# A change to a kernel

A Trainium2 kernel in raw Bass. Each change is traced through the code before it is run; then its result is given, and at the end why.

## The inputs

From the reference program:

~~~python
kernel_name = 'mk_gnn_resnorm_d1_gnn_r32_26100f'
_drawn_inputs = setup_inputs
def setup_inputs(seed: int=0):
    np.random.seed(seed)
    _w = jnp.asarray
    def _rec_inputs():
        import jax
        import jax.numpy as jnp
        _gk = jax.random.key(seed)
        x = -0.000202 + 1 * jax.random.normal(jax.random.fold_in(_gk, 1), (3125, 64), jnp.float32)
        _s = jax.random.randint(jax.random.fold_in(_gk, 2), (50000,), 0, 3125, jnp.int32)
        _d = jax.random.randint(jax.random.fold_in(_gk, 3), (50000,), 0, 3125, jnp.int32)
        _loop = jnp.arange(3125, dtype=jnp.int32)
        src = jnp.concatenate([_s, _d, _loop])
        dst = jnp.concatenate([_d, _s, _loop])
        _o = jnp.argsort(dst, stable=True)
        src = src[_o]
        dst = dst[_o]
        edge_attr_32 = -5.16925e-05 + 1.00005 * jax.random.normal(jax.random.fold_in(_gk, 12), (103125, 32), jnp.float32)
        return (x, src, dst, edge_attr_32)
    x, src, dst, edge_attr_32 = _rec_inputs()
    def _L0_gnn_setup():
        import jax, jax.numpy as jnp
        import numpy as np
        N_NODES = 3125
        N_EDGES = 100000
        EDGE_OUT = 32
        HID = 128
        NODE_OUT = 64
        N_GRAPHS = 16
        key = jax.random.key(seed)
        ks = jax.random.split(key, 9)
        x = jax.random.normal(ks[0], (N_NODES, 64), dtype=jnp.float32)
        edge_index = jax.random.randint(ks[1], (2, N_EDGES), 0, N_NODES, dtype=jnp.int64)
        edge_attr = jax.random.normal(ks[2], (N_EDGES, EDGE_OUT), dtype=jnp.float32)
        u = jax.random.normal(ks[3], (N_GRAPHS, 1), dtype=jnp.float32)
        batch = jnp.sort(jax.random.randint(ks[4], (N_NODES,), 0, N_GRAPHS, dtype=jnp.int64))
        d_in = 3 * EDGE_OUT + 1
        W1 = jax.random.normal(ks[5], (d_in, HID), dtype=jnp.float32) / np.sqrt(d_in)
        b1 = jnp.zeros((HID,), dtype=jnp.float32)
        W2 = jax.random.normal(ks[6], (HID, NODE_OUT), dtype=jnp.float32) / np.sqrt(HID)
        b2 = jnp.zeros((NODE_OUT,), dtype=jnp.float32)
        return {'x': x, 'edge_index': edge_index, 'edge_attr': edge_attr, 'u': u, 'batch': batch, 'W1': W1, 'b1': b1, 'W2': W2, 'b2': b2}
    _L0_gnn_all = _L0_gnn_setup()
    _L0_gnn_in = {k: v for k, v in _L0_gnn_all.items() if k in ('u', 'W1', 'b1', 'W2', 'b2')}
    del _L0_gnn_all
    return {'x': x, 'src': src, 'dst': dst, 'edge_attr_32': edge_attr_32, 'L0_gnn_u': _L0_gnn_in['u'], 'L0_gnn_W1': _L0_gnn_in['W1'], 'L0_gnn_b1': _L0_gnn_in['b1'], 'L0_gnn_W2': _L0_gnn_in['W2'], 'L0_gnn_b2': _L0_gnn_in['b2']}
def setup_inputs(seed=0):
    import zlib
    import numpy as np
    out = dict(_drawn_inputs(seed))
    spreads = {'L0_gnn_b1': (0.0, 0.278), 'L0_gnn_b2': (0.0, 0.1)}
    factors = {'L0_gnn_u': 2.897}
    for name, (base, spread) in spreads.items():
        noise = np.random.default_rng([zlib.crc32(name.encode()), seed]).standard_normal(out[name].shape)
        drawn = base * np.exp(spread * noise) if base else spread * noise
        out[name] = jnp.asarray(drawn.astype(out[name].dtype))
    for name, factor in factors.items():
        out[name] = (out[name] * factor).astype(out[name].dtype)
    return out
~~~

## The kernel

This version passes the check below. Parts that the changes do not touch are left out, as marked.

~~~python
import concourse.bass as bass
from concourse import mybir
from contextlib import ExitStack
F32 = mybir.dt.float32
BF16 = mybir.dt.bfloat16
F16 = mybir.dt.float16
I32 = mybir.dt.int32
U32 = mybir.dt.uint32
ALU = mybir.AluOpType
ACT = mybir.ActivationFunctionType
AX = mybir.AxisListType
P = 128
N_NODES = 3125
N_EDGES = 103125
FE = 32
FN = 64
FR = 2 * FE
HID = 128
LO = 33
HI = P - LO
BT = 8
GB = 10
HALF = GB // 2
GT = GB * BT
N_GROUPS = N_EDGES // (P * GT)
N_BATCH = N_GROUPS * GB
MAIN = N_GROUPS * GT
REST = N_EDGES - P * MAIN
REST_T = REST // P
TAIL = REST - P * REST_T
# ... lines 31 to 37 stand in the diff
NODE_J = N_NODES // NODE_P
CHUNK = 134
FMAX = 3.4028234663852886e38
ROUND = 12582912.0
EPS = 1e-5
RING_J = 5
FIRST_GROUP = [sum(PARTS[:s]) for s in range(NP_ + 1)]
M = [PARTS[s] * GT + (RT if s == NP_ - 1 else 0) for s in range(NP_)]
CHUNKS = []
for _m in M:
    _n = -(-_m // CHUNK)
    _step = -(-_m // _n)
# ... lines 50 to 64 stand in the diff
    ends_d = [nc.dram_tensor(f"ends_{s}", [HI * LO], F32, kind="Internal").ap() for s in range(NP_)]
    counts_d = [nc.dram_tensor(f"counts_{s}", [HI * LO], F32, kind="Internal").ap() for s in range(NP_)]
    def by_partition(a):
        return a.rearrange("(p n) -> p n", p=NODE_P)
    with ExitStack() as ctx:
        def sb(name, shape, dt=F32):
            return ctx.enter_context(nc.sbuf_tensor(name, shape, dt))
        def bank(name, dt=F32):
            return ctx.enter_context(nc.psum_tensor(name, [P, 512 if dt == F32 else 1024], dt))
        def sem(name):
            return ctx.enter_context(nc.semaphore(name))
# ... lines 76 to 81 left out
        row_f = sb("row_f", [P, 1])
# ... lines 83 to 86 left out
        before = sb("before", [P, P], BF16)
# ... lines 88 to 104 left out
        runs = sb("runs", [P, 2, LO, SLOT])
# ... lines 106 to 111 left out
        place = sb("place", [P, GB, BT], U32)
# ... lines 113 to 115 left out
        has_n = sb("has_n", [NODE_P, NP_, NODE_J])
        cap_n = sb("cap_n", [NODE_P, NP_, NODE_J])
# ... lines 118 to 120 left out
        at_n = sb("at_n", [NODE_P, NP_, NODE_J], U32)
        head_p = sb("head_p", [NODE_P, RING_J, P], BF16)
        head_c = sb("head_c", [NODE_P, RING_J, MMAX], BF16)
        same = sb("same", [P, MMAX])
        cap = sb("cap", [P, MMAX])
# ... lines 126 to 131 stand in the diff
        xs = sb("xs", [P, 2, CHUNK, FE])
        rs = sb("rs", [P, 2, CHUNK, FR])
        last = sb("last", [P, FR])
        tails = sb("tails", [FR, P])
# ... lines 136 to 139 left out
        carry = sb("carry", [P, FR])
        mended = sb("mended", [P, NP_, FR])
        got = sb("got", [NODE_P, 2, NODE_J, FR])
        feat = sb("feat", [NODE_P, NODE_J, 3 * FE])
        cnt_all = sb("cnt_all", [NODE_P, NODE_J])
        cnt_1 = sb("cnt_1", [NODE_P, NODE_J])
        inv = sb("inv", [NODE_P, NODE_J])
        has_all = sb("has_all", [NODE_P, NODE_J])
# ... lines 148 to 150 left out
        b1_s = sb("b1_s", [HID, 1])
        bias1 = sb("bias1", [HID, 1])
        w2_s = sb("w2_s", [HID, FN])
        b2_s = sb("b2_s", [1, FN])
# ... lines 155 to 160 stand in the diff
        y = rs[0:NODE_P, 0, 0:NODE_J, :]
        sq = rs[0:NODE_P, 0, NODE_J:2 * NODE_J, :]
        o_s = rs[0:NODE_P, 0, 2 * NODE_J:3 * NODE_J, :]
        mean = sb("mean", [NODE_P, NODE_J])
        var = sb("var", [NODE_P, NODE_J])
        std = sb("std", [NODE_P, NODE_J])
        rstd = sb("rstd", [NODE_P, NODE_J])
        hot_tp = [bank(f"hot_tp{k}", BF16) for k in range(2)]
        match = [bank(f"match{k}") for k in range(2)]
        steps_p = bank("steps_p")
        entry_p = bank("entry_p")
        hist_p = bank("hist_p")
        misc_p = bank("misc_p")
# ... lines 174 to 178 left out
        x_loaded = sem("x_loaded")
        dve_step = sem("dve_step")
# ... lines 181 to 196 left out
        picked_ready = sem("picked_ready")
# ... lines 198 to 209 left out
        rs_out = [sem(f"rs_out{k}") for k in range(2)]
# ... lines 211 to 213 left out
        carry_tr = sem("carry_tr")
        carry_ready = sem("carry_ready")
# ... lines 216 to 222 stand in the diff
        ft_p = sem("ft_p")
        ft_ready = sem("ft_ready")
        h_p = sem("h_p")
        h_ready = sem("h_ready")
# ... lines 227 to 232 stand in the diff
            return [p for p in PLAN if p[0] == kind]
        def batches(s):
            return FIRST_GROUP[s] * GB, FIRST_GROUP[s + 1] * GB, s == NP_ - 1
        class Steps:
            def __init__(self):
                self.n = 0
            def inc(self, ins):
                ins.then_inc(dve_step, 1)
                self.n = self.n + 1
            def wait(self, eng):
                eng.wait_ge(dve_step, self.n)
        block = ctx.enter_context(nc.Block())
        @block.sync
        def _(sp):
            sp.dma_start(key_i[:, 0:MAIN], src[0:P * MAIN].rearrange("(p t) -> p t", p=P)).then_inc(key_loaded, 16)
            sp.dma_start(key_i[:, MAIN:MAIN + REST_T],
                         src[P * MAIN:N_EDGES - TAIL].rearrange("(p t) -> p t", p=P)).then_inc(key_loaded, 16)
            sp.wait_ge(made, 1)
# ... lines 251 to 253 left out
            def load_rows(g):
                for h in range(2):
                    if not (isinstance(g, int) and g == 0):
                        sp.wait_ge(scattered, g * GB - GB + HALF * h + HALF)
# ... lines 258 to 264 left out
            sp.dma_start(b1_s[:, :], b1.rearrange("(p a) -> p a", a=1)).then_inc(w_loaded, 16)
            sp.dma_start(w2_s[:, :], w2).then_inc(w_loaded, 16)
            sp.dma_start(b2_s[:, :], b2.rearrange("(a n) -> a n", a=1)).then_inc(w_loaded, 16)
            sp.dma_start(x_s[:, :, :].rearrange("p a b -> p (a b)"),
                         x.rearrange("(p j) f -> p (j f)", p=NODE_P)).then_inc(x_loaded, 16)
            def load_chunk(s, c):
                k = FIRST_CHUNK[s] + c
                if c == 0:
                    sp.wait_ge(scattered, batches(s)[1] + (s == NP_ - 1))
                    if s == NP_ - 1:
                        sp.wait_ge(pad_out, 16)
                if k >= 2:
                    sp.wait_ge(scanned, k - 1)
                a, b = CHUNKS[s][c]
                sp.dma_start(xs[:, k % 2, 0:b - a, :].rearrange("p a b -> p (a b)"),
                             sorted_d[s].rearrange("(p m) f -> p (m f)", p=P)[:, a * FE:b * FE]).then_inc(xs_in[k % 2], 16)
            for s in range(NP_):
# ... lines 282 to 287 left out
                if s == NP_ - 1:
                    sp.wait_ge(scattered, N_BATCH - GB + 1)
                    sp.dma_start(rows[:, 0, 0:REST_T, :].rearrange("p a b -> p (a b)"),
                                 edges[P * MAIN:N_EDGES - TAIL, :].rearrange("(p t) f -> p (t f)", p=P)).then_inc(rest_in, 16)
# ... lines 292 to 300 stand in the diff
            pool.iota(diff[:, :], pattern=[[1, P]], base=0, channel_multiplier=-1).then_inc(made, 1)
            pool.iota(ramp_i[:, :], pattern=[[1, 512]], base=0, channel_multiplier=0).then_inc(made, 1)
            pool.iota(row0[:, :], pattern=[[0, 1]], base=0, channel_multiplier=1).then_inc(made, 1)
            pool.iota(slot_i[:, :], pattern=[[0, LO], [1, SLOT]], base=0, channel_multiplier=0).then_inc(made, 1)
            def scatter_tile(s, slot, t, n, par):
                pool.indirect_dma_start(
                    out=sorted_d[s], out_offset=bass.IndirectOffsetOnAxis(ap=place[0:n, slot, t:t + 1], axis=0),
                    in_=rows[0:n, slot, t, :], in_offset=None).then_inc(scat[par], 16)
            def retire(b, par, only=None):
                pool.wait_ge(scat[par], (b - par) * (8 * BT) + 16 * BT if only is None else only)
                pool.sem_inc(scattered, 1)
            def scatter_group(s, g, at_start=False):
                for k in range(GB):
                    b = g * GB + k
                    pool.wait_ge(place_ready, b + 1)
                    if k % HALF == 0:
                        pool.wait_ge(rows_in[k // HALF], g * 16 + 16)
# ... lines 318 to 322 left out
            def mend_rows(s):
                k0, k1 = FIRST_CHUNK[s], FIRST_CHUNK[s + 1]
                pool.wait_ge(carry_ready, s + 1)
                for par in range(2):
                    n = len([k for k in range(k1) if k % 2 == par])
                    if n:
                        pool.wait_ge(rs_out[par], 16 * n)
# ... lines 330 to 336 stand in the diff
                    in_=mended[:, s, :], in_offset=None).then_inc(mend_out, 16)
            def fetch_nodes(s):
                pool.wait_ge(mend_out, 16 * (s + 1))
                if s >= 2:
                    pool.wait_ge(got_used, s - 1)
# ... lines 342 to 355 stand in the diff
                    pool.wait_ge(rest_in, 32)
                    for t in range(RT):
                        scatter_tile(NP_ - 1, 0, t, P if t < REST_T else TAIL, 0)
                    retire(N_BATCH - 1, 1)
# ... lines 360 to 367 stand in the diff
            def copy_batch(b, par, nt=BT):
                act.wait_ge(step_cnt, b + 1)
                if not (isinstance(b, int) and b < 2):
                    act.wait_ge(parts_ready, b - 1)
                nc.scalar.copy(steps[0:HI, par, :, 1:1 + nt],
                               steps_p[0:HI, 0:LO * BT].rearrange("p (l t) -> p l t", t=BT)[:, :, 0:nt]).then_inc(steps_ready, 1)
# ... lines 374 to 388 left out
            for step in PLAN:
                if step[0] == "count":
                    s = step[1]
                    act.wait_ge(table_ready, s + 1)
                    act.dma_start(ends_d[s].rearrange("(p n) -> p n", p=HI), ends[0:HI, :]).then_inc(table_out, 16)
                    act.dma_start(counts_d[s].rearrange("(p n) -> p n", p=HI), hist[0:HI, :]).then_inc(table_out, 16)
                elif step[0] == "load":
                    s = step[1]
                    act.wait_ge(table_out, 32 * (s + 1))
                    act.dma_start(end_n[:, s, :], by_partition(ends_d[s][0:N_NODES])).then_inc(table_in, 16)
                    act.dma_start(cnt_n[:, s, :], by_partition(counts_d[s][0:N_NODES])).then_inc(table_in, 16)
                elif step[0] == "place":
                    if not started:
                        started = True
                        copy_batch(0, 0)
                    def pair(b0, short_next=False):
# ... lines 405 to 412 stand in the diff
                    with act.Fori(first_b, last_b - 2 * short, 2) as b:
                        pair(b)
                    if short:
# ... lines 416 to 418 left out
                elif step[0] == "scan":
# ... lines 420 to 423 left out
                    act.dma_start(scanned_d[s].rearrange("(p m) f -> p (m f)", p=P)[:, a * FR:b * FR],
                                  rs[:, k % 2, 0:b - a, :].rearrange("p a b -> p (a b)")).then_inc(rs_out[k % 2], 16)
                elif step[0] == "carry" and step[1] == 0:
                    act.wait_ge(const_ready, 1)
                    act.dma_start(sorted_d[NP_ - 1][P * M[NP_ - 1] - PAD:P * M[NP_ - 1], :],
                                  ramp32[0:PAD, 0:FE]).then_inc(pad_out, 16)
# ... lines 430 to 444 stand in the diff
                pe.wait_ge(c_hot, a + 1)
                for t in range(nt):
                    ins = nc.tensor.matmul(hist_p[0:HI, 0:LO], hot_c[:, par, t, 0:HI], hot_c[:, par, t, HI:P],
# ... lines 448 to 484 left out
            for step in PLAN:
                if step[0] == "count":
                    s = step[1]
                    a0, a1, short = batches(s)
# ... lines 489 to 506 left out
                    if s == NP_ - 1:
                        pe.wait_ge(w_loaded, 96)
                        pe.wait_ge(table_ready, NP_)
                        nc.tensor.matmul(hist_p[:, 200:201], w1_u[:, :], u_s[:, :], start=True, stop=True).then_inc(bias_p, 1)
                        nc.tensor.matmul(hist_p[0:NODE_P, 128:128 + FN], one_row[:, 0:NODE_P], b2_s[:, :],
                                         start=True, stop=True).then_inc(bias_p, 1)
                elif step[0] == "place":
                    if not started:
                        started = True
                        turn_batch(0, 0)
                    def pair(b0, short_next=False):
# ... lines 518 to 525 stand in the diff
                    with pe.Fori(first_b, last_b - 2 * short, 2) as b:
                        pair(b)
                    if short:
# ... lines 529 to 543 left out
                elif step[0] == "carry":
# ... lines 545 to 551 left out
                    pe.wait_ge(carried_ready, s + 1)
                    nc.tensor.transpose(misc_p[:, 3 * P:3 * P + FR], carried[:, :], ident[0:FR, 0:FR]).then_inc(carry_tr, 1)
# ... lines 554 to 574 stand in the diff
                    nc.tensor.matmul(match[q % 2][:, 0:n], w1_s[:, :], ft[:, q % 2, 0:n],
                                     start=True, stop=True).then_inc(h_p, 1)
                if k >= 2:
                    q = k - 2
# ... lines 579 to 585 stand in the diff
                                               start=True, stop=True)
                    ins.then_inc(y_p, 1)
        @block.vector
        def _(dve):
# ... lines 590 to 596 left out
            def count_batch(a, par, nt=BT):
                if not (isinstance(a, int) and a < 2):
                    dve.wait_ge(c_used, a - 1)
                one_hots(hot_c[:, par, :, :], a * BT, nt).then_inc(c_hot, 1)
            def hot_batch(b, par, nt=BT):
                if not (isinstance(b, int) and b < 2):
                    dve.wait_ge(hot_tr, b - 1)
                    dve.wait_ge(picked_ready, b - 1)
                one_hots(hot[:, par, :, :], b * BT, nt).then_inc(hot_ready, 1)
            BSTEPS = 4
            def place_batch(b, par, slot, n0, nt=BT, nxt=BT, ring_used=True):
                dve.wait_ge(steps_ready, b + 1)
                dve.wait_ge(dve_step, n0)
                v.tensor_copy(steps[0:HI, par, :, 0], runs[0:HI, 1 - par, :, SLOT - 1]).then_inc(dve_step, 1)
                dve.wait_ge(dve_step, n0 + 1)
                flat = lambda a: a[0:HI, par, :, :].rearrange("p a b -> p (a b)")
                v.tensor_tensor_scan(flat(runs), keep[0:HI, :], flat(steps), 0.0, ALU.mult, ALU.add).then_inc(dve_step, 1)
                dve.wait_ge(dve_step, n0 + 2)
                if not (isinstance(b, int) and b < 2):
                    dve.wait_ge(entry_ready, b - 1)
                v.tensor_copy(flat(part1), flat(runs)).then_inc(dve_step, 1)
                dve.wait_ge(dve_step, n0 + 3)
                v.tensor_tensor(flat(part2), flat(runs), flat(part1), ALU.subtract).then_inc(parts_ready, 1)
                if nxt:
                    hot_batch(b + 1, 1 - par, nxt)
                dve.wait_ge(entry_ready, b + 1)
                v.tensor_tensor(picked[:, 0:nt, :], entry_p[:, 0:nt * LO].rearrange("p (t l) -> p t l", l=LO),
                                hot[:, par, 0:nt, HI:P], ALU.mult).then_inc(picked_ready, 1)
                dve.wait_ge(picked_ready, b + 1)
                v.tensor_reduce(base[:, 0:nt], picked[:, 0:nt, :], AX.X, ALU.add).then_inc(dve_step, 1)
                dve.wait_ge(dve_step, n0 + 4)
                dve.wait_ge(rank_ready, b * 2 + 2)
                if ring_used:
                    dve.wait_ge(scattered, b - GB + 1)
                v.tensor_tensor(place[:, slot, 0:nt], base[:, 0:nt], rank[:, par, 0:nt], ALU.add).then_inc(place_ready, 1)
# ... lines 632 to 644 left out
            v.memset(runs[:, :, :, :], 0.0)
# ... lines 646 to 651 stand in the diff
            st.wait(dve)
            st.inc(v.tensor_scalar(hi_f[:, :], key_f[:, :], 1.0 / LO, 0.5 / LO - 0.5, ALU.mult, ALU.add))
            st.wait(dve)
            st.inc(v.tensor_scalar(hi_f[:, :], hi_f[:, :], ROUND, ROUND, ALU.add, ALU.subtract))
            st.wait(dve)
            v.tensor_copy(hi_b[:, :], hi_f[:, :])
            st.inc(v.scalar_tensor_tensor(lo_b[:, :], hi_f[:, :], -float(LO), key_f[:, :], ALU.mult, ALU.add))
            st.wait(dve)
            started = False
            rings = 0
            for step in PLAN:
                if step[0] == "count":
                    s = step[1]
                    a0, a1, short = batches(s)
# ... lines 666 to 680 left out
                    st.wait(dve)
                    st.inc(v.tensor_tensor_scan(incl[0:HI, :], ones_lo[0:HI, :], hist[0:HI, :], 0.0, ALU.mult, ALU.add))
                    st.wait(dve)
                    st.inc(v.tensor_copy(tot1[0:HI, :], incl[0:HI, LO - 1:LO]))
                    st.wait(dve)
                    v.tensor_tensor(tot2[0:HI, :], incl[0:HI, LO - 1:LO], tot1[0:HI, :], ALU.subtract).then_inc(hist_read, 1)
                    dve.wait_ge(offs_ready, s + 1)
                    st.inc(v.tensor_scalar(ends[0:HI, :], incl[0:HI, :], hist_p[0:HI, 64:65], None, ALU.add))
                    st.wait(dve)
                    v.tensor_tensor(starts[0:HI, s, :], ends[0:HI, :], hist[0:HI, :], ALU.subtract).then_inc(table_ready, 1)
                    dve.wait_ge(table_ready, s + 1)
                elif step[0] == "place":
# ... lines 693 to 725 stand in the diff
                elif step[0] == "heads":
# ... lines 727 to 732 left out
                    st.wait(dve)
                    st.inc(v.tensor_scalar(hp_n[:, :], beg_n[:, :], 1.0 / M[s], 0.5 / M[s] - 0.5, ALU.mult, ALU.add))
                    st.inc(v.tensor_scalar(cap_n[:, s, :], has_n[:, s, :], 2.0, 1.0, ALU.mult, ALU.subtract))
                    st.wait(dve)
                    st.inc(v.tensor_scalar(hp_n[:, :], hp_n[:, :], ROUND, ROUND, ALU.add, ALU.subtract))
                    st.inc(v.tensor_scalar(cap_n[:, s, :], cap_n[:, s, :], FMAX, None, ALU.mult))
                    st.wait(dve)
                    st.inc(v.scalar_tensor_tensor(hc_n[:, :], hp_n[:, :], -float(M[s]), beg_n[:, :], ALU.mult, ALU.add))
                    st.wait(dve)
                    st.inc(v.scalar_tensor_tensor(hp_n[:, :], has_n[:, s, :], -2.0 * P, hp_n[:, :], ALU.mult, ALU.add))
                    st.wait(dve)
                    st.inc(v.tensor_scalar(hp_n[:, :], hp_n[:, :], 2.0 * P, None, ALU.add))
                    st.wait(dve)
# ... lines 746 to 759 left out
                    st.wait(dve)
# ... lines 761 to 763 left out
                    st.wait(dve)
                    st.inc(v.tensor_reduce(first[:, :], far[:, 1:m], AX.X, ALU.min))
                    st.inc(v.tensor_scalar(cap[:, 0:m], same[:, 0:m], 2.0, 1.0, ALU.mult, ALU.subtract))
                    st.wait(dve)
                    st.inc(v.tensor_scalar(cap[:, 0:m], cap[:, 0:m], FMAX, None, ALU.mult))
# ... lines 769 to 775 stand in the diff
                    st.wait(dve)
                    st.inc(v.tensor_scalar(mend_at[:, s:s + 1], mend_f[:, :], -1.0, None, ALU.add))
                    st.wait(dve)
                elif step[0] == "scan":
# ... lines 780 to 784 left out
                    if k >= 2:
                        dve.wait_ge(rs_out[k % 2], 16 * (k // 2))
# ... lines 787 to 797 left out
                elif step[0] == "carry":
# ... lines 799 to 807 left out
                    st.wait(dve)
                    mx = slice(FE, FR)
                    for t in (link_a, link_b):
                        st.inc(v.tensor_scalar(t[mx, :], t[mx, :], 2.0, 1.0, ALU.mult, ALU.subtract))
                        st.wait(dve)
                        st.inc(v.tensor_scalar(t[mx, :], t[mx, :], FMAX, None, ALU.mult))
                        st.wait(dve)
# ... lines 815 to 818 left out
                    st.wait(dve)
# ... lines 820 to 822 left out
                    v.tensor_copy(carry[:, :], misc_p[:, 3 * P:3 * P + FR]).then_inc(carry_ready, 1)
                elif step[0] == "mend":
# ... lines 825 to 827 left out
                    v.tensor_tensor(mended[:, s, 0:FE], mended[:, s, 0:FE], carry[:, 0:FE], ALU.add)
# ... lines 829 to 835 stand in the diff
                    m_sum = a_sum if s == 0 else g[:, :, 0:FE]
                    m_max = a_max if s == 0 else g[:, :, FE:FR]
                    ins = v.tensor_tensor(m_sum, g[:, :, 0:FE], has_n[:, s, :].unsqueeze(2).to_broadcast(shape), ALU.mult)
# ... lines 839 to 841 left out
                    if s:
                        st.inc(ins)
                        st.wait(dve)
                        v.tensor_tensor(a_sum, a_sum, m_sum, ALU.add)
                        ins = v.tensor_tensor(a_max, a_max, m_max, ALU.max)
# ... lines 847 to 902 stand in the diff
    import concourse.bacc as _bacc
# ... lines 904 to 915 left out
~~~

## The check

Each version is built for the chip and then run in the instruction-level simulator with its race detector on. The run must end, and the outputs must be finite and agree with the reference within bounds. A version can fail by a data race, a semaphore race, a deadlock, NaN or inf, wrong values, a read of memory that it has not written, or a refusal by the build. The simulator fills memory that was never written with NaN and refuses most reads of bytes that still belong to an earlier tile.

## Change 1, to the kernel above

~~~diff
--- before.py
+++ after.py
@@ -31,7 +31,7 @@
 RT = REST_T + (TAIL > 0)
 TILES = MAIN + RT
 PAD = P * RT - REST
-PARTS = [1, 5, 4]
+PARTS = [2, 5, 3]
 NP_ = len(PARTS)
 SLOT = BT + 1
 NODE_P = 125
@@ -50,15 +50,18 @@
     CHUNKS.append([(c * _step, min((c + 1) * _step, _m)) for c in range(_n)])
 FIRST_CHUNK = [sum(len(c) for c in CHUNKS[:s]) for s in range(NP_ + 1)]
 MMAX = max(M)
-PLAN = [("count", 0), ("place", 0, 1), ("count", 1), ("load", 0), ("place", 1, 2),
-        ("heads", 0), ("scan", 0, 0), ("carry", 0), ("place", 2, 3), ("mend", 0),
-        ("load", 1), ("place", 3, 4), ("fetched", 0), ("count", 2), ("place", 4, 6), ("place", 6, 7),
-        ("heads", 1), ("scan", 1, 0), ("scan", 1, 1), ("scan", 1, 2), ("carry", 1),
-        ("place", 7, 8), ("load", 2), ("place", 8, 9), ("mend", 1), ("place", 9, 10), ("rest",), ("fetched", 1),
-        ("heads", 2), ("scan", 2, 0), ("scan", 2, 1), ("scan", 2, 2), ("carry", 2), ("mend", 2), ("fetched", 2)]
-POOL_PLAN = [("scatter", 0, 1), ("scatter", 1, 2), ("mend", 0), ("scatter", 2, 3), ("fetch", 0),
-             ("scatter", 3, 6), ("scatter", 6, 8), ("mend", 1), ("scatter", 8, 9), ("fetch", 1),
-             ("scatter", 9, 10), ("rest",), ("mend", 2), ("fetch", 2)]
+PLAN = [("count", 0), ("place", 0, 10), ("count", 1), ("load", 0), ("place", 10, 15),
+        ("heads", 0), ("scan", 0, 0), ("scan", 0, 1), ("carry", 0), ("place", 15, 20), ("mend", 0),
+        ("load", 1), ("place", 20, 30), ("count", 2), ("place", 30, 35), ("place", 35, 40),
+        ("heads", 1), ("scan", 1, 0), ("place", 40, 42), ("scan", 1, 1), ("place", 42, 45),
+        ("scan", 1, 2), ("carry", 1), ("place", 45, 46), ("load", 2), ("place", 46, 47), ("mend", 1),
+        ("place", 47, 50), ("rest",), ("heads", 2), ("scan", 2, 0), ("fetched", 0), ("scan", 2, 1), ("carry", 2),
+        ("fetched", 1), ("mend", 2)]
+POOL_PLAN = [("scatter", 0, 2), ("scatter", 2, 3), ("mend", 0), ("scatter", 3, 4), ("put", 0),
+             ("scatter", 4, 7), ("scatter", 7, 9), ("mend", 1), ("scatter", 9, 10),
+             ("rest",), ("put", 1), ("fetch", 0), ("fetch", 1), ("mend", 2), ("put", 2), ("fetch", 2)]
+for _s, _c in enumerate(CHUNKS):
+    assert [p[2] for p in PLAN if p[:2] == ("scan", _s)] == list(range(len(_c)))
 def gnn_kernel(nc, x, src, edges, u, w1, b1, w2, b2, out):
     sorted_d = [nc.dram_tensor(f"sorted_{s}", [P * M[s], FE], F32, kind="Internal").ap() for s in range(NP_)]
     scanned_d = [nc.dram_tensor(f"scanned_{s}", [P * M[s], FR], F32, kind="Internal").ap() for s in range(NP_)]
@@ -126,6 +129,7 @@
         far = sb("far", [P, MMAX])
         first = sb("first", [P, 1])
         mend_f = sb("mend_f", [P, 1])
+        limit = sb("limit", [P, NP_])
         mend_at = sb("mend_at", [P, NP_], U32)
         whole = sb("whole", [P, 1])
         links = sb("links", [P, 2, FR], BF16)
@@ -155,6 +159,7 @@
         one_row = sb("one_row", [1, P])
         x_s = sb("x_s", [NODE_P, NODE_J, FN])
         COLS = 4 * NODE_P
+        NB = -(-NODE_J // 4)
         blocks = [(j, min(j + 4, NODE_J)) for j in range(0, NODE_J, 4)]
         ft = xs[:, :, :, :].rearrange("p a b c -> p (a b c)")[0:3 * FE, 0:2 * COLS].rearrange("p (a b) -> p a b", a=2)
         ht = xs[:, :, :, :].rearrange("p a b c -> p (a b c)")[:, 2 * COLS:4 * COLS].rearrange("p (a b) -> p a b", a=2)
@@ -216,7 +221,8 @@
         mend_in = sem("mend_in")
         mend_done = sem("mend_done")
         mend_out = sem("mend_out")
-        fetch_in = sem("fetch_in")
+        fetch_in = [sem(f"fetch_in{s}") for s in range(NP_ - 1)]
+        fetch_last = [sem(f"fetch_last{k}") for k in range(len(range(0, NODE_J, 4)))]
         got_used = sem("got_used")
         bias_p = sem("bias_p")
         feat_ready = sem("feat_ready")
@@ -227,6 +233,8 @@
         y_p = sem("y_p")
         var_ready = sem("var_ready")
         std_ready = sem("std_ready")
+        centred = sem("centred")
+        sq_ready = sem("sq_ready")
         o_ready = sem("o_ready")
         out_done = sem("out_done")
         def runs_of(kind):
@@ -292,9 +300,12 @@
                     sp.dma_start(rows[0:TAIL, 0, REST_T, :], edges[N_EDGES - TAIL:N_EDGES, :]).then_inc(rest_in, 16)
                 for c in range(len(CHUNKS[s])):
                     load_chunk(s, c)
-            sp.wait_ge(o_ready, 1)
-            sp.dma_start(out.rearrange("(p j) f -> p (j f)", p=NODE_P), o_s.rearrange("p a b -> p (a b)")).then_inc(out_done, 16)
-            sp.wait_ge(out_done, 16)
+            cuts = [0, NB - 2, NB]
+            for k in range(2):
+                a, b = blocks[cuts[k]][0], blocks[cuts[k + 1] - 1][1]
+                sp.wait_ge(o_ready, cuts[k + 1])
+                sp.dma_start(out.rearrange("(p j) f -> p j f", p=NODE_P)[:, a:b, :], o_s[:, a:b, :]).then_inc(out_done, 16)
+            sp.wait_ge(out_done, 32)
         @block.gpsimd
         def _(pool):
             pool.memset(key_i[:, TILES - 1:TILES], N_NODES).then_inc(made, 1)
@@ -330,7 +341,7 @@
                 pool.indirect_dma_start(
                     out=mended[:, s, :], out_offset=None, in_=scanned_d[s],
                     in_offset=bass.IndirectOffsetOnAxis(ap=mend_at[:, s:s + 1], axis=0)).then_inc(mend_in, 16)
-            def unmend_rows(s):
+            def put_rows(s):
                 pool.wait_ge(mend_done, s + 1)
                 pool.indirect_dma_start(
                     out=scanned_d[s], out_offset=bass.IndirectOffsetOnAxis(ap=mend_at[:, s:s + 1], axis=0),
@@ -342,14 +353,15 @@
                 for j in range(NODE_J):
                     pool.indirect_dma_start(
                         out=got[:, s % 2, j, :], out_offset=None, in_=scanned_d[s],
-                        in_offset=bass.IndirectOffsetOnAxis(ap=at_n[:, s, j:j + 1], axis=0)).then_inc(fetch_in, 16)
+                        in_offset=bass.IndirectOffsetOnAxis(ap=at_n[:, s, j:j + 1], axis=0)).then_inc(
+                            fetch_last[j // 4] if s == NP_ - 1 else fetch_in[s], 16)
             for step in POOL_PLAN:
                 if step[0] == "scatter":
                     part = max(s for s in range(NP_) if FIRST_GROUP[s] <= step[1])
                     if step[1] == 0:
                         scatter_group(part, 0, at_start=True)
-                    else:
-                        with pool.Fori(step[1], step[2]) as g:
+                    if step[2] > 1:
+                        with pool.Fori(max(step[1], 1), step[2]) as g:
                             scatter_group(part, g)
                 elif step[0] == "rest":
                     pool.wait_ge(place_ready, N_BATCH + 1)
@@ -360,8 +372,9 @@
                     retire(N_BATCH, 0, only=(N_BATCH // 2) * 16 * BT + 16 * RT)
                 elif step[0] == "mend":
                     mend_rows(step[1])
+                elif step[0] == "put":
+                    put_rows(step[1])
                 elif step[0] == "fetch":
-                    unmend_rows(step[1])
                     fetch_nodes(step[1])
         @block.scalar
         def _(act):
@@ -405,8 +418,8 @@
                         for par in range(2):
                             rank_batch(b0 + par, par)
                             copy_batch(b0 + par + 1, 1 - par, RT if short_next and par else BT)
-                    first_b, last_b = step[1] * GB, step[2] * GB
-                    if step[1] == 0:
+                    first_b, last_b = 2 * step[1], 2 * step[2]
+                    if first_b == 0:
                         pair(0)
                         first_b = 2
                     short = last_b == N_BATCH
@@ -430,15 +443,30 @@
             act.wait_ge(bias_p, 1)
             nc.scalar.activation(bias1[:, :], hist_p[:, 200:201], ACT.Identity, bias=b1_s[:, 0:1]).then_inc(h_ready, 1)
             act.wait_ge(h_ready, 1)
-            for k, (a, b) in enumerate(blocks):
-                act.wait_ge(h_p, k + 1)
-                if k >= 2:
-                    act.wait_ge(y_p, k - 1)
-                n = (b - a) * NODE_P
-                nc.scalar.activation(ht[:, k % 2, 0:n], match[k % 2][:, 0:n], ACT.Relu,
-                                     bias=bias1[:, 0:1]).then_inc(h_ready, 1)
-            act.wait_ge(var_ready, 1)
-            nc.scalar.activation(std[:, :], var[:, :], ACT.Sqrt).then_inc(std_ready, 1)
+            for k in range(NB + 3):
+                if k < NB:
+                    a, b = blocks[k]
+                    n = (b - a) * NODE_P
+                    act.wait_ge(ft_p, k + 1)
+                    if k >= 2:
+                        act.wait_ge(h_p, k - 1)
+                    nc.scalar.copy(ft[:, k % 2, 0:n], [misc_p, hist_p][k % 2][0:3 * FE, 0:n]).then_inc(ft_ready, 1)
+                if 0 <= k - 1 < NB:
+                    q = k - 1
+                    n = (blocks[q][1] - blocks[q][0]) * NODE_P
+                    act.wait_ge(h_p, q + 1)
+                    if q >= 2:
+                        act.wait_ge(y_p, q - 1)
+                    nc.scalar.activation(ht[:, q % 2, 0:n], match[q % 2][:, 0:n], ACT.Relu,
+                                         bias=bias1[:, 0:1]).then_inc(h_ready, 1)
+                if 0 <= k - 2 < NB:
+                    a, b = blocks[k - 2]
+                    act.wait_ge(centred, k - 1)
+                    nc.scalar.activation(sq[:, a:b, :], y[:, a:b, :], ACT.Square).then_inc(sq_ready, 1)
+                if 0 <= k - 3 < NB:
+                    a, b = blocks[k - 3]
+                    act.wait_ge(var_ready, k - 2)
+                    nc.scalar.activation(std[:, a:b], var[:, a:b], ACT.Sqrt).then_inc(std_ready, 1)
         @block.tensor
         def _(pe):
             def count_batch(a, par, nt, first, final):
@@ -518,8 +546,8 @@
                         for par in range(2):
                             match_batch(b0 + par, par)
                             turn_batch(b0 + par + 1, 1 - par, RT if short_next and par else BT)
-                    first_b, last_b = step[1] * GB, step[2] * GB
-                    if step[1] == 0:
+                    first_b, last_b = 2 * step[1], 2 * step[2]
+                    if first_b == 0:
                         pair(0)
                         first_b = 2
                     short = last_b == N_BATCH
@@ -554,21 +582,19 @@
             pe.wait_ge(carry_ready, NP_)
             pe.wait_ge(h_ready, 1)
             y_banks = [steps_p, entry_p]
-            for k in range(len(blocks) + 2):
-                if k < len(blocks):
+            for k in range(NB + 2):
+                if k < NB:
                     a, b = blocks[k]
-                    if k == 0:
-                        pe.wait_ge(feat_ready, 1)
+                    pe.wait_ge(feat_ready, k + 1)
                     if k >= 2:
                         pe.wait_ge(ft_ready, k - 1)
                     for j in range(a, b):
                         ins = nc.tensor.transpose([misc_p, hist_p][k % 2][0:3 * FE, (j - a) * NODE_P:(j - a + 1) * NODE_P],
                                                   feat[:, j, :], ident[0:NODE_P, 0:NODE_P])
                     ins.then_inc(ft_p, 1)
-                if 1 <= k <= len(blocks):
+                if 1 <= k <= NB:
                     q = k - 1
-                    a, b = blocks[q]
-                    n = (b - a) * NODE_P
+                    n = (blocks[q][1] - blocks[q][0]) * NODE_P
                     pe.wait_ge(ft_ready, q + 1)
                     if q >= 2:
                         pe.wait_ge(h_ready, q)
@@ -579,7 +605,7 @@
                     a, b = blocks[q]
                     pe.wait_ge(h_ready, q + 2)
                     if q >= 2:
-                        pe.wait_ge(picked_ready, N_BATCH + 1 + q - 1)
+                        pe.wait_ge(centred, q - 1)
                     for j in range(a, b):
                         ins = nc.tensor.matmul(y_banks[q % 2][0:NODE_P, (j - a) * FN:(j - a + 1) * FN],
                                                ht[:, q % 2, (j - a) * NODE_P:(j - a + 1) * NODE_P], w2_s[:, :],
@@ -646,6 +672,12 @@
             st.inc(v.memset(cnt_all[:, :], 0.0))
             st.wait(dve)
             v.tensor_scalar(before[:, :], before[:, :], -4.0, None, ALU.add).then_inc(const_ready, 1)
+            for s in range(NP_):
+                if s < NP_ - 1:
+                    v.memset(limit[:, s:s + 1], float(M[s]))
+            st.inc(v.tensor_scalar(limit[:, NP_ - 1:NP_], row_f[:, :], float(P - 1), -float(PAD), ALU.is_equal, ALU.mult))
+            st.wait(dve)
+            st.inc(v.tensor_scalar(limit[:, NP_ - 1:NP_], limit[:, NP_ - 1:NP_], float(M[NP_ - 1]), None, ALU.add))
             dve.wait_ge(key_loaded, 32)
             dve.wait_ge(key_tail, 16)
             st.inc(v.tensor_copy(key_f[:, :], key_i[:, :]))
@@ -693,33 +725,34 @@
                     if not started:
                         started = True
                         hot_batch(0, 0)
-                    g_first, g_last = step[1], step[2]
-                    if g_first in FIRST_GROUP:
-                        st.inc(v.tensor_copy(runs[0:HI, 1, :, SLOT - 1], starts[0:HI, FIRST_GROUP.index(g_first), :]))
-                    n_base = st.n
-                    if g_first == 0:
-                        for b in range(2):
-                            place_batch(b, b, b, n_base + BSTEPS * b, ring_used=False)
-                        with dve.Fori(1, HALF) as k:
-                            for par in range(2):
-                                place_batch(k * 2 + par, par, k * 2 + par, k * (2 * BSTEPS) + (n_base + BSTEPS * par),
-                                            ring_used=False)
-                        g_first = 1
-                        n_base += GB * BSTEPS
-                    short = g_last == N_GROUPS
-                    if g_first < g_last:
-                        assert not short or g_last - g_first == 1
-                        with dve.Fori(g_first, g_last) as g:
-                            with dve.Fori(0, HALF - short) as k:
-                                for par in range(2):
-                                    place_batch(g * GB + k * 2 + par, par, k * 2 + par,
-                                                g * (GB * BSTEPS) + k * (2 * BSTEPS) + (n_base + BSTEPS * (par - g_first * GB)))
-                        if short:
-                            for par in range(2):
-                                k = GB - 2 + par
-                                place_batch(N_BATCH - GB + k, par, k, n_base + BSTEPS * k, nxt=RT if par else BT)
-                        n_base += (g_last - g_first) * GB * BSTEPS
-                    st.n = n_base
+                    q, q_last = step[1], step[2]
+                    if q % HALF == 0 and q // HALF in FIRST_GROUP:
+                        st.inc(v.tensor_copy(runs[0:HI, 1, :, SLOT - 1], starts[0:HI, FIRST_GROUP.index(q // HALF), :]))
+                    def place_pair(g, k, n0, short_next=False):
+                        for par in range(2):
+                            place_batch(g * GB + k * 2 + par, par, k * 2 + par, n0 + BSTEPS * par,
+                                        nxt=RT if short_next and par else BT, ring_used=not (isinstance(g, int) and g == 0))
+                    if q == 0:
+                        place_pair(0, 0, st.n)
+                        q, st.n = 1, st.n + 2 * BSTEPS
+                    short = q_last == N_BATCH // 2
+                    q_loops = q_last - short
+                    while q < q_loops:
+                        g, k = q // HALF, q % HALF
+                        if k == 0 and q_loops - q >= HALF:
+                            n = (q_loops - q) // HALF
+                            with dve.Fori(g, g + n) as gg:
+                                with dve.Fori(0, HALF) as kk:
+                                    place_pair(gg, kk, gg * (2 * HALF * BSTEPS) + kk * (2 * BSTEPS) + (st.n - g * 2 * HALF * BSTEPS))
+                            n *= HALF
+                        else:
+                            n = min(HALF - k, q_loops - q)
+                            with dve.Fori(k, k + n) as kk:
+                                place_pair(g, kk, kk * (2 * BSTEPS) + (st.n - k * 2 * BSTEPS))
+                        q, st.n = q + n, st.n + 2 * BSTEPS * n
+                    if short:
+                        place_pair(N_GROUPS - 1, HALF - 1, st.n, short_next=True)
+                        st.n += 2 * BSTEPS
                 elif step[0] == "rest":
                     place_batch(N_BATCH, 0, 0, st.n, RT, 0)
                     st.n += BSTEPS
@@ -769,7 +802,7 @@
                     st.inc(v.tensor_scalar(whole[:, :], first[:, :], 0.5, None, ALU.is_gt))
                     st.inc(v.tensor_scalar(mend_f[:, :], first[:, :], float(MMAX), None, ALU.add))
                     st.wait(dve)
-                    st.inc(v.tensor_scalar(mend_f[:, :], mend_f[:, :], float(m), None, ALU.min))
+                    st.inc(v.tensor_tensor(mend_f[:, :], mend_f[:, :], limit[:, s:s + 1], ALU.min))
                     st.inc(v.tensor_tensor(links[:, 1, :], links[:, 0, :], whole[:, 0:1].to_broadcast([P, FR]), ALU.mult))
                     st.wait(dve)
                     st.inc(v.scalar_tensor_tensor(mend_f[:, :], row_f[:, :], float(m), mend_f[:, :], ALU.mult, ALU.add))
@@ -829,7 +862,7 @@
                     v.tensor_tensor(mended[:, s, FE:FR], mended[:, s, FE:FR], carry[:, FE:FR], ALU.max).then_inc(mend_done, 1)
                 elif step[0] == "fetched":
                     s = step[1]
-                    dve.wait_ge(fetch_in, 16 * NODE_J * (s + 1))
+                    dve.wait_ge(fetch_in[s], 16 * NODE_J)
                     shape = [NODE_P, NODE_J, FE]
                     g = got[:, s % 2, :, :]
                     a_sum, a_max = feat[:, :, 0:FE], feat[:, :, FE:2 * FE]
@@ -847,56 +880,60 @@
                     ins.then_inc(got_used, 1)
                     dve.wait_ge(got_used, s + 1)
                     if s == NP_ - 2:
+                        st.inc(v.tensor_scalar(cnt_1[:, :], cnt_all[:, :], 1.0, None, ALU.max))
+                        st.inc(v.tensor_scalar(has_all[:, :], cnt_all[:, :], 1.0, None, ALU.min))
+                        st.wait(dve)
+                        st.inc(v.reciprocal(inv[:, :], cnt_1[:, :]))
+                        for par in range(2):
+                            dve.wait_ge(rs_out[par], 16 * len([k for k in range(FIRST_CHUNK[-1]) if k % 2 == par]))
                         dve.wait_ge(bias_p, 2)
                         dve.wait_ge(x_loaded, 16)
                         st.inc(v.tensor_tensor(x_s[:, :, :], x_s[:, :, :],
                                                hist_p[0:NODE_P, 128:128 + FN].unsqueeze(1).to_broadcast([NODE_P, NODE_J, FN]),
                                                ALU.add))
-            shape = [NODE_P, NODE_J, FE]
-            st.inc(v.tensor_scalar(cnt_1[:, :], cnt_all[:, :], 1.0, None, ALU.max))
-            st.inc(v.tensor_scalar(has_all[:, :], cnt_all[:, :], 1.0, None, ALU.min))
-            st.wait(dve)
-            st.inc(v.reciprocal(inv[:, :], cnt_1[:, :]))
-            st.wait(dve)
-            st.inc(v.tensor_tensor(feat[:, :, 2 * FE:3 * FE], feat[:, :, 0:FE], inv[:, :].unsqueeze(2).to_broadcast(shape), ALU.mult))
-            v.tensor_tensor(feat[:, :, FE:2 * FE], feat[:, :, FE:2 * FE], has_all[:, :].unsqueeze(2).to_broadcast(shape),
-                            ALU.mult).then_inc(feat_ready, 1)
-            y_banks = [steps_p, entry_p]
-            for par in range(2):
-                dve.wait_ge(rs_out[par], 16 * len([k for k in range(FIRST_CHUNK[-1]) if k % 2 == par]))
-            def add_block(q):
-                a, b = blocks[q]
-                dve.wait_ge(y_p, q + 1)
-                v.tensor_tensor(y[:, a:b, :], x_s[:, a:b, :],
-                                y_banks[q % 2][0:NODE_P, 0:(b - a) * FN].rearrange("p (a b) -> p a b", b=FN),
-                                ALU.add).then_inc(picked_ready, 1)
-            for k, (a, b) in enumerate(blocks):
-                n = (b - a) * NODE_P
-                dve.wait_ge(ft_p, k + 1)
-                if k >= 2:
-                    dve.wait_ge(h_p, k - 1)
-                v.tensor_copy(ft[:, k % 2, 0:n], [misc_p, hist_p][k % 2][0:3 * FE, 0:n]).then_inc(ft_ready, 1)
-                if k >= 2:
-                    add_block(k - 2)
-            for q in range(len(blocks) - 2, len(blocks)):
-                add_block(q)
-            dve.wait_ge(picked_ready, N_BATCH + 1 + len(blocks))
-            full_shape = [NODE_P, NODE_J, FN]
-            st.inc(v.tensor_reduce(mean[:, :], y, AX.X, ALU.add))
-            st.wait(dve)
-            st.inc(v.tensor_scalar(mean[:, :], mean[:, :], 1.0 / FN, None, ALU.mult))
-            st.wait(dve)
-            st.inc(v.tensor_tensor(y, y, mean[:, :].unsqueeze(2).to_broadcast(full_shape), ALU.subtract))
-            st.wait(dve)
-            st.inc(v.tensor_tensor(sq, y, y, ALU.mult))
-            st.wait(dve)
-            st.inc(v.tensor_reduce(var[:, :], sq, AX.X, ALU.add))
-            st.wait(dve)
-            v.tensor_scalar(var[:, :], var[:, :], 1.0 / FN, EPS, ALU.mult, ALU.add).then_inc(var_ready, 1)
-            dve.wait_ge(std_ready, 1)
-            st.inc(v.reciprocal(rstd[:, :], std[:, :]))
-            st.wait(dve)
-            v.tensor_tensor(o_s, y, rstd[:, :].unsqueeze(2).to_broadcast(full_shape), ALU.mult).then_inc(o_ready, 1)
+            for k in range(NB + 4):
+                if k < NB:
+                    a, b = blocks[k]
+                    sh = [NODE_P, b - a, FE]
+                    s = NP_ - 1
+                    g = got[:, s % 2, a:b, :]
+                    wide = lambda t: t[:, a:b].unsqueeze(2).to_broadcast(sh)
+                    dve.wait_ge(fetch_last[k], 16 * (b - a))
+                    st.inc(v.tensor_tensor(g[:, :, 0:FE], g[:, :, 0:FE], wide(has_n[:, s, :]), ALU.mult))
+                    st.inc(v.tensor_tensor(g[:, :, FE:FR], g[:, :, FE:FR], wide(cap_n[:, s, :]), ALU.min))
+                    st.wait(dve)
+                    st.inc(v.tensor_tensor(feat[:, a:b, 0:FE], feat[:, a:b, 0:FE], g[:, :, 0:FE], ALU.add))
+                    st.inc(v.tensor_tensor(feat[:, a:b, FE:2 * FE], feat[:, a:b, FE:2 * FE], g[:, :, FE:FR], ALU.max))
+                    st.wait(dve)
+                    v.tensor_tensor(feat[:, a:b, 2 * FE:3 * FE], feat[:, a:b, 0:FE], wide(inv), ALU.mult)
+                    v.tensor_tensor(feat[:, a:b, FE:2 * FE], feat[:, a:b, FE:2 * FE], wide(has_all), ALU.mult).then_inc(feat_ready, 1)
+                if 0 <= k - 2 < NB:
+                    q = k - 2
+                    a, b = blocks[q]
+                    dve.wait_ge(y_p, q + 1)
+                    st.inc(v.tensor_tensor(y[:, a:b, :], x_s[:, a:b, :],
+                                           [steps_p, entry_p][q % 2][0:NODE_P, 0:(b - a) * FN].rearrange("p (a b) -> p a b", b=FN),
+                                           ALU.add))
+                    st.wait(dve)
+                    st.inc(v.tensor_reduce(mean[:, a:b], y[:, a:b, :], AX.X, ALU.add))
+                    st.wait(dve)
+                    v.scalar_tensor_tensor(y[:, a:b, :], mean[:, a:b].unsqueeze(2).to_broadcast([NODE_P, b - a, FN]), -1.0 / FN,
+                                           y[:, a:b, :], ALU.mult, ALU.add).then_inc(centred, 1)
+                if 0 <= k - 3 < NB:
+                    a, b = blocks[k - 3]
+                    dve.wait_ge(sq_ready, k - 2)
+                    st.inc(v.tensor_reduce(var[:, a:b], sq[:, a:b, :], AX.X, ALU.add))
+                    st.wait(dve)
+                    v.tensor_scalar(var[:, a:b], var[:, a:b], 1.0 / FN, EPS, ALU.mult, ALU.add).then_inc(var_ready, 1)
+                if 0 <= k - 4 < NB:
+                    q = k - 4
+                    a, b = blocks[q]
+                    dve.wait_ge(std_ready, q + 1)
+                    st.inc(v.reciprocal(rstd[:, a:b], std[:, a:b]))
+                    dve.wait_ge(centred, q + 1)
+                    st.wait(dve)
+                    v.tensor_tensor(o_s[:, a:b, :], y[:, a:b, :], rstd[:, a:b].unsqueeze(2).to_broadcast([NODE_P, b - a, FN]),
+                                    ALU.mult).then_inc(o_ready, 1)
 _INS = ["x", "src", "edge_attr_32", "L0_gnn_u", "L0_gnn_W1", "L0_gnn_b1", "L0_gnn_W2", "L0_gnn_b2"]
 def kernel(**inputs):
     import numpy as _np
~~~

### Trace

1. Inventory by hunk.
- `PARTS` [2,5,3].
- `PLAN` in pairs of batches, `POOL_PLAN` with "put", and an assert on scan lists.
- `limit` is new SBUF, `NB` a new count.
- `fetch_in` becomes a list; `fetch_last`, `centred`, `sq_ready` are new semaphores.
- SP stores `out` in two pieces.
- Pool splits `put_rows` from fetch and scatters group 0 and a loop in one step.
- ACT and PE loops use `2 * step[1]`.
- ACT takes the `ft` copies, Square and Sqrt per block.
- PE waits `feat_ready` k+1 and `centred`.
- DVE sets `limit`, has a new place loop, clamps `mend_f` by `limit`, waits `fetch_in[s]`, and runs a pipelined tail.

2. Constants. N_GROUPS=10, N_BATCH=100, MAIN=800, REST=725, REST_T=5, TAIL=85, RT=6, PAD=43. M=[160,400,246], FIRST_GROUP=[0,2,7,10]. Chunks number 2, 3, 2, so FIRST_CHUNK=[0,2,5,7]. PLAN scans (0,0..1), (1,0..2), (2,0..1), which satisfies the assert. MMAX stays 400, so the large tensors keep their size; `limit` adds 12 bytes a partition.

3. DVE place arithmetic. `("place",0,10)`: pair 0 runs statically, q=1, st.n+8. Then g=0, k=1, n=min(4,9)=4, `Fori(1,5)`, count `kk*8 + (st.n - 8)`; at kk=1 this is st.n. Then q=5, n=1, `Fori(1,2)` around `Fori(0,5)`: 40*gg+8*kk+(st.n-40), again st.n first. For 20..30, n=2 groups, then n=10 pairs, +80. The last step, 47..50: q_loops=49, g=9, k=2, n=2, then the static pair (9,4) with `nxt` BT and RT. Batches 98 and 99 are right. `runs` is seeded at q=0, 10 and 35, after counts 0, 1 and 2. `g * GB + k * 2` puts an int in front of a loop expression; whether the builder takes that is not shown, though it is ordinary operator support.

4. ACT and PE ranges. (80,84), (84,90), (90,92), (92,94), then `Fori(94,98,2)` and the short pair. The pipelined next-batch turn and copy cross step borders as before, and the batches partition 0..99.

5. Can the place ring and Pool block each other? The explicit `retire(N_BATCH - 1, 1)` in "rest" shows that a batch retires during the next one. Place 30..39 needs `scattered` 21..30; 30 needs batch 30 scattered, which is Pool's step after mend 0. Mend 0 waits `carry_ready` 1, which DVE gives before place 15..20. `put 0` follows scatter 3 and needs DVE mend 0, after place 39. No cycle. Place 80..89 needs up to 80, so group 8's first rows must be loaded. SP first issues chunk (1,2), k=4, which waits `scanned` 3; that is scan (1,0), before place 40. Scan (1,0) needs `scattered` 70, so batch 70 placed: place 35..40 precedes it. Place 94..99 needs up to 90, so Pool must pass mend 1: carry 1 is already done. SP's row-loop lines 282 to 287 are left out; they must load the group after each part, as the old plan also needed.

6. End of the Pool plan. Rest, put 1 (mend_done 2 given before place 47), fetch 0 (mend_out 16), fetch 1 (32), mend 2 (carry_ready 3). DVE's carry 2 comes after `fetched 0`, fed by fetch 0, which precedes mend 2. `fetched 1` uses fetch 1, and DVE mend 2 follows. Put 2 then fetch 2, which waits `got_used` 1: `fetched 0` has released slot 0. Slot 1 has just one earlier user. No hang, no overwrite.

7. Semaphore mixing in fetches? `fetch_in[s]` waits all 25*16. `fetch_last[j // 4]` gets 4 increments of 16 for blocks 0..5 and one for block 6; the wait is `16 * (b - a)`. Each is the full total, so partial DMA completions cannot satisfy it.

8. Does later work destroy delayed data? `has_n`, `cap_n`, `at_n`, `mended` and `mend_at` are indexed by part. `carry` is read by mend 0, 1 and 2 before each next carry. `hist_p` columns 128..191 are read later than before, past heads 2 and carry 2; in the old plan the same columns survived heads 1 and carry 1 after count 2, so the code for those steps leaves them intact. Splitting the scans of part 1 by places leaves `same`, `cap`, `xs`, `rs` alone, since place_batch names none.

9. `limit`. Row 127 gets -43+246=203, other rows 246. Pads occupy columns 203..245 of row 127, so index 127*246+202 is its last real row. For parts 0 and 1 the memset values are M. The two operations on column 2 have `st.wait` between them; the memsets precede an incremented op on the same engine and are read far later. `row_f`'s writer is left out; the preceding `st.wait` stands before this use.

10. Tail, first trips. DVE k=0: masks `got`, waits, updates `feat`, waits, multiplies by `inv` and `has_all`, feat_ready 1. `inv` was issued in `fetched 1` with `st.inc`, and the block's first `st.wait` covers it. Whether `cnt_all` is already complete rests on unseen lines; heads 2 has run by then, and `fetched` prints no update of it. PE k=0 transposes; ACT k=0 copies to `ft`. At k=2 PE: transpose 2 needs feat_ready 3, ft_ready 1; hidden matmul 1 needs ft_ready 2; y matmul 0 needs h_ready 2, from ACT k=1. DVE k=2 then gets y_p 1 and gives centred 1, on which ACT k=2's Square waits after its copy and Relu. DVE k=3: y_p 2, then sq_ready 1. ACT k=3 Sqrt waits var_ready 1, from DVE k=3. DVE k=4 waits std_ready 1.

11. Middle and last trips. At k=5, ACT copy needs ft_p 6, h_p 4; PE y 3 needs h_ready 5, centred 2: the read of bank 1 by block 1 is done. DVE's y 3 needs y_p 4. All sources are earlier trips or earlier places of this trip. PE ends at k=8 with y 6; ACT at k=9 with Sqrt 6; DVE at k=10 with o 6. The loop bounds NB+2, NB+3 and NB+4 fit.

12. PSUM banks. `misc_p`/`hist_p`: PE reuses after `ft_ready` k-1, ACT's read of k-2. `match`: reuse after h_ready q, the Relu of q-2. `steps_p`/`entry_p`: centred q-1. `bias1` is read under h_ready 1 before PE begins. ACT may read PSUM and write SBUF in fp32.

13. Aliases. `y`, `sq`, `o_s` are rs slot 0 rows 0..24, 25..49, 50..74. The wait on rs_out 64 and 48 sits in `fetched 1`, after all scans. ACT's `sq` write is behind `centred`. `ft` and `ht` in `xs` are written after feat_ready, thus after DVE's last scan. Is `y` read by Square while DVE writes? DVE writes only other blocks, and `o_s` is disjoint.

14. Same-engine hazards. Add, reduce and centring of y are each separated by `st.wait`; the output waits `centred` q+1 and `st.wait`, so the Trainium skill's VectorE warning about same-engine read-after-write is met. The arithmetic y - mean_sum/64 is right.

15. Output. cuts=[0,5,7]: columns 0..20 after o_ready 5, 20..25 after 7, final wait 32 covers both DMAs.

16. Weighing. No fault is found. The riskiest new access is the reuse of y's PSUM banks by PE, closed by `pe.wait_ge(centred, q - 1)`; the remaining doubt lies in left-out SP row loads, `cnt_all` and the int-first expression. The forecast is a pass.

Verdict before the run: it passes the check (chance of passing: 84 in 100).

### Result

The version failed with a data race.

~~~text
PsumBankConflict: PSUM bank conflict (core 0): DVE READ(hist_p) and the earlier Activation READ(hist_p) both use PSUM bank 6, partitions 0-31, and nothing orders them: the earlier instruction is Activation instruction #1029 and engine DVE is only synchronized with Activation instructions through #1026.
Prior Instruction I-3351 : ACT Activation wait:S[bias_p]>=1 out=[dt.float32@bias1_set:[[1, 128], [1, 1]]] in=[dt.float32@hist_p_set+200:[[512, 128], [1, 1]], dt.float32@b1_s_set:[[1, 128], [1, 1]], 1, 0] func=ActivationFunctionType.Identity  update:S[h_ready]++1
Current Instruction I-8060 : DVE TensorTensor wait:S[x_loaded]>=16 out=[dt.float32@x_s_set:[[1600, 125], [1, 1600]]] in=[dt.float32@x_s_set:[[1600, 125], [1, 1600]], dt.float32@hist_p_set+128:[[512, 125], [0, 25], [1, 64]]] op=AluOpType.add  update:S[dve_step]++1
~~~

## Trying a fix

The message names two reads of `hist_p`, bank 6: the Activation instruction #1029, which makes `bias1` from column 200, and the DVE add of columns 128 onward into `x_s`. DVE is synchronized with Activation only through #1026. In the old `PLAN`, `("fetched", 1)` preceded the scans of part 2, and ACT's stores of those chunks, likely held by `scanned`, put `bias1` after the DVE read. The new `PLAN` moves it behind `("scan", 2, 1)`. `bias_p` orders both readers only after PE. The repair here orders them; `h_ready` already marks the `bias1` read and needs no new semaphore. Another order changed by moving plan steps: `("put", 1)` now precedes `("fetch", 0)`, so both puts have been issued when `mend_out` 16 is waited for. In the diff `put_rows` also first waits for the earlier puts, as a precaution.

~~~diff
--- before.py
+++ after.py
@@ -343,4 +343,6 @@
                     in_offset=bass.IndirectOffsetOnAxis(ap=mend_at[:, s:s + 1], axis=0)).then_inc(mend_in, 16)
             def put_rows(s):
+                if s:
+                    pool.wait_ge(mend_out, 16 * s)
                 pool.wait_ge(mend_done, s + 1)
                 pool.indirect_dma_start(
@@ -888,4 +890,5 @@
                             dve.wait_ge(rs_out[par], 16 * len([k for k in range(FIRST_CHUNK[-1]) if k % 2 == par]))
                         dve.wait_ge(bias_p, 2)
+                        dve.wait_ge(h_ready, 1)
                         dve.wait_ge(x_loaded, 16)
                         st.inc(v.tensor_tensor(x_s[:, :, :], x_s[:, :, :],
~~~

DVE's read now follows ACT's. ACT needs only `bias_p` 1 and its last chunk store, both fed by earlier DVE steps, so no cycle appears; later `h_ready` increments follow the counted one on the same engine. The Pool wait asks only for puts already issued, so it cannot block. In the tail PE stands between all readers of a bank. The unexecuted tail and unseen lines remain the risk. Chance of passing: 87 in 100.

The patched version passed the check.

The pass confirms that with `dve.wait_ge(h_ready, 1)` no bank conflict or later fault is reported; the patched version was not run on a chip. That wait cures the fault, and gives up only a free order of two reads. The `mend_out` wait was not tested alone, and the failing run reported nothing there. `act.wait_ge(bias_p, 1)` counts one PE matmul; raising it to 2 would no longer leave the second to plan order.

## Why change 1 failed

The rule comes from the message and from the Trainium skill's PSUM page: ScalarE and VectorE may not touch one bank in the same quadrant together, even when both read and their columns differ. Before the change the order of the plan kept these lines apart, likely through the wait before ACT's chunk store, which stands in left-out lines. On a chip, overlapping reads raise `PSUM_COLLISION` and can return wrong data, so a run could end in that error or with wrong values (not run).

The trace in hindsight. Step 12 went wrong. It took the PSUM banks as PE against one reader, and closed `hist_p` with "ACT's read of k-2" and `bias1` with "before PE begins". It never set ACT's activation against DVE's read of the same bank.

Step 8 did notice that "`hist_p` columns 128..191 are read later than before". It asked only whether the contents survive, not which other engine reads that bank, at whatever column. Step 13 even noted that the `rs_out` wait comes after all scans, which is where ACT becomes free to read. Step 16 carried the gap on.

Step 6 listed put 1 before fetch 0 with "mend_out 16" and took the count as put 0's. Step 7 asked whether partial completions can satisfy a wait, but only for the fetch semaphores. No run reported anything there, and the failing run had passed that wait. The chunk numbers of step 2, the loop bases of step 3 and the output cuts of step 15 hold.

To carry over. When a change moves a PSUM access past the last handshake with another engine, list every engine's accesses to that bank in the same 32-partition quadrant, reads and other columns included, and find what orders each pair from two engines.
